# A change to a kernel

A Trainium2 kernel in raw Bass. Each change is traced through the code before it is run; then its result is given, and at the end why.

## The inputs

From the reference program:

~~~python
kernel_name = 'mk_cond_resid_d2_seqx_r8_66e575'
~~~

The reference program's inputs, by name, type and shape:

~~~text
x: float32 [8, 128, 512]
itok_B_0_15: int32 [8]
itok_Bx16_0_63: int32 [8, 16]
itok_B_207_1644: int32 [8]
L0_cond_weight: float32 [16, 512, 512]
L1_cond_Wq: float32 [4096, 512]
L1_cond_Wk: float32 [1024, 512]
L1_cond_Wv: float32 [1024, 512]
L1_cond_Wo: float32 [512, 4096]
L1_cond_q_norm_w: float32 [128]
L1_cond_k_norm_w: float32 [128]
L1_cond_k_cache: float32 [64, 32, 8, 128]
L1_cond_v_cache: float32 [64, 32, 8, 128]
~~~

## The kernel

This version passes the check below. Parts that the changes do not touch are left out, as marked.

~~~python
from contextlib import ExitStack
import numpy as np
import concourse.bass as bass
from concourse import mybir
F32 = mybir.dt.float32
F32R = mybir.dt.float32r
BF16 = mybir.dt.bfloat16
F16 = mybir.dt.float16
I32 = mybir.dt.int32
ALU = mybir.AluOpType
ACT = mybir.ActivationFunctionType
P = 128
NB = 8
NK = 8
G = 4
HID = 512
D = 128
NT = 4
# ... lines 19 to 21 left out
NU = NB * NK
EPS = 1e-6
WC = 512
NWC = 10
NWS = 13
# ... lines 27 to 40 left out
NA = 12
LAST = NU - 1
# ... lines 43 to 57 left out
def at_period(table, period, slot=None):
    found = []
    for hk in range(NK):
# ... lines 61 to 73 left out
def build(nc, x, xt, lw, wall, kv, ids_lens, table, pages, qkw, consts, iota, out):
    with ExitStack() as ctx:
# ... lines 76 to 85 left out
        acc = sb("acc", [P, NB, HID])
        wh = sb("wh", [P, NWS * WC], F32R)
        wl = sb("wl", [P, NWS * WC], F32R)
# ... lines 89 to 92 left out
        iot = sb("iot", [NB, NT * P], F16)
# ... lines 94 to 100 left out
        qh = sb("qh", [P, 2, G * P], F32R)
        ql = sb("ql", [P, 2, G * P], F32R)
        kh = sb("kh", [P, 2, KEYS], F32R)
        kl = sb("kl", [P, 2, KEYS], F32R)
        vh = sb("vh", [P, 2, NT, D], F32R)
        vl = sb("vl", [P, 2, NT, D], F32R)
        vnh = sb("vnh", [P, 3, D], F32R)
        vnl = sb("vnl", [P, 3, D], F32R)
        pr = sb("pr", [P, 2 * G, KEYS])
        turned = sb("turned", [P, 5, G * P], F16)
        pth = sb("pth", [P, 3, G * P], F32R)
        ptl = sb("ptl", [P, 3, G * P], F32R)
        oh = sb("oh", [P, G * P], F32R)
        ol = sb("ol", [P, G * P], F32R)
# ... lines 115 to 125 left out
        tabb = sb("tabb", [P, NB * NT], I32)
# ... lines 127 to 132 left out
        tabf = sb("tabf", [P, NB * NT])
        kidx = sb("kidx", [P, NB * NT], I32)
# ... lines 135 to 137 left out
        qkw_s = acc[:, NB - 4, 0:2 * D]
# ... lines 139 to 141 left out
        sn = acc[:, NB - 2, :].rearrange("p (b f) -> p b f", b=NB)
        cs = acc[:, NB - 3, :].rearrange("p (b f) -> p b f", b=NB)
# ... lines 144 to 149 left out
        rawv = [raw[:, 2 * HID * n + HID:2 * HID * (n + 1)].rearrange("p (t d) -> p t d", t=NT)
# ... lines 151 to 158 left out
        S = pb("S", [P, 2, 512])
        T = pb("T", [P, 2, 512])
        O = pb("O", [P, 512])
        Q = pb("Q", [P, 512])
        KV = pb("KV", [P, 512])
        Y = pb("Y", [P, 512])
# ... lines 165 to 169 left out
        d_out = sem("d_out")
# ... lines 171 to 185 left out
        p_q, p_kv, p_qt, p_kt, p_s, p_t, p_pv, p_y = (
            sem("p_q"), sem("p_kv"), sem("p_qt"), sem("p_kt"), sem("p_s"), sem("p_t"), sem("p_pv"),
            sem("p_y"))
        a_sqk, a_vn, a_sqq, a_exp, a_kc, a_kn, a_q, a_p, a_o = (
            sem("a_sqk"), sem("a_vn"), sem("a_sqq"), sem("a_exp"), sem("a_kc"), sem("a_kn"),
            sem("a_q"), sem("a_p"), sem("a_o"))
        v_max, v_rc, v_qm1, v_qm2, v_km, v_vn, v_kadd = (
            sem("v_max"), sem("v_rc"), sem("v_qm1"), sem("v_qm2"), sem("v_km"), sem("v_vn"),
            sem("v_kadd"))
        v_kn, v_q, v_p, v_o, v_y = sem("v_kn"), sem("v_q"), sem("v_p"), sem("v_o"), sem("v_y")
        g_vhi, g_vlo, g_kc, g_qadd, g_var, g_rst, g_norm = (
            sem("g_vhi"), sem("g_vlo"), sem("g_kc"), sem("g_qadd"), sem("g_var"), sem("g_rst"),
            sem("g_norm"))
        v_sm, a_f1, v_f2, g_pl = sem("v_sm"), sem("a_f1"), sem("v_f2"), sem("g_pl")
        a_norm, v_norm = sem("a_norm"), sem("v_norm")
        copy = nc.dram_tensor("cache_rows", (2 * NK, NB, NPG, PSZ * D), F32, kind="Internal").ap()
        mask_rows = nc.dram_tensor("mask_rows", (NB, NT * P), BF16, kind="Internal").ap()
        kt_regs = [nc.sync.alloc_register(f"page{j}") for j in range(4)]
        id_reg = nc.sync.alloc_register("id")
        copy_regs = [nc.scalar.alloc_register(f"copied{j}") for j in range(8)]
        def bc(src, n):
            return src.unsqueeze(0).broadcast_to([P, n])
        def slot(u, g):
            return (u % 2) * G + g if u < NA else (G * (u - NA) + g) % RING
        def lower16(u, g):
            return pr[:, slot(u, g), 0:KEYS // 2].bitcast(F16)
        def turned_at(u, t):
            if u == LAST:
                return S[:, t - 2, :] if t in (2, 3) else T[:, t % 2, :]
# ... lines 215 to 222 stand in the diff
            return 16 * ((u - NA) // 2 + 1)
        def load_kt(e, regs, v, t):
            if v >= 2 and t == 0:
                e.wait_ge(g_kc, v - 1)
            first_page = NPG * v + 4 * t
            e.load(regs, page[0:1, first_page:first_page + 4])
            numbers = [e.snap(r, min_val=0, max_val=63) for r in regs]
            for j in range(4):
                k = 4 * t + j
                e.dma_start(
                    rawk[v % 2][:, k * PSZ:(k + 1) * PSZ],
                    kv[1, bass.ds(numbers[j], 1), :].rearrange("a (p n) -> (a p) n", p=P)
                ).then_inc(d_rawk[v % 2], 16)
        def load_k(e, v):
            hk, b = divmod(v, NB)
            if v < NL + NB:
                e.wait_ge(d_copy[b], 16 * NPG)
# ... lines 240 to 245 left out
        def l0_bank(b):
            return Y[:, :] if b <= 3 else KV[:, :]
        def w_cols(hk, c):
            n = (NWC * hk + c) % NWS
            return slice(n * WC, (n + 1) * WC)
# ... lines 251 to 255 left out
        def x_cols(b):
            return slice(b * P, (b + 1) * P)
# ... lines 258 to 261 left out
        def _(e):
            def load_x(b):
# ... lines 264 to 284 left out
                e.dma_start(acc[:, b, :], x[b]).then_inc(d_x[b % 2], 16)
# ... lines 286 to 300 left out
            def load_v(v):
# ... lines 302 to 304 left out
                e.wait_ge(g_vlo, v - 1 if v <= NA else v)
# ... lines 306 to 308 left out
            def turn_upper(u, g):
                if g == 0:
                    if u == NA:
                        e.wait_ge(l_mm, NB)
                    elif u == NA + 1:
                        e.wait_ge(p_t, 5 * NA)
                    else:
                        e.wait_ge(a_p, 5 * (u - 2) + 5)
# ... lines 317 to 319 left out
            def turn_lower(u, g):
                if g == 0:
                    if u == NA:
                        e.wait_ge(l_mm, NB)
                    elif u >= NA + 2:
# ... lines 325 to 328 left out
            def store(w):
                e.wait_ge(v_y, w + 1)
                e.dma_start(out[w % NB], acc[:, w % NB, :]).then_inc(d_out, 16)
# ... lines 332 to 334 left out
            def load_mask(u):
                if u >= 2:
                    e.wait_ge(v_max, 4 * (u - 1))
                e.dma_start(mask[:, u % 2, 0:NT * P], bc(mask_rows[u % NB], NT * P)
# ... lines 339 to 345 left out
            for t in range(2, NT):
                load_kt(e, kt_regs, 0, t)
            e.wait_ge(c_rows, 1)
            e.dma_start(mask_rows, mask[0:NB, 1, 0:NT * P]).then_inc(d_rows, 16)
# ... lines 350 to 353 left out
            for t in range(1, NT):
# ... lines 355 to 357 left out
            for i in range(0, NA):
                if i + 1 >= 2:
                    load_mask(i + 1)
                if i + 2 < NL:
                    for t in range(NT):
                        load_kt(e, kt_regs, i + 2, t)
                else:
                    load_k(e, i + 2)
                if i + 3 < NB:
                    load_x(i + 3)
                if NL <= i + 2 < NA:
                    load_v(i + 2)
                for b, t in copies_of(i):
                    copy_pages(b, t)
                next_weights(i)
            for i in range(NA, NU + 2):
                if NA <= i - 1 < LAST:
                    turn_upper(i - 1, 2)
                    turn_upper(i - 1, 3)
                    turn_lower(i - 1, 2)
# ... lines 378 to 383 stand in the diff
                    copy_pages(b, t)
                if i < LAST:
                    turn_upper(i, 0)
                if i < NU:
                    load_v(i)
                if i < LAST:
                    turn_lower(i, 0)
# ... lines 391 to 400 stand in the diff
                if t == 0:
                    e.wait_ge(c_kidx, 1)
                    if v >= 2:
                        e.wait_ge(g_vlo, v - 1)
                e.indirect_dma_start(
                    out=rawv[v % 2][:, t, :], out_offset=None,
                    in_=kv.rearrange("c a (r d) -> (c a r) d", d=D),
                    in_offset=bass.IndirectOffsetOnAxis(
                        ap=kidx[:, NT * v + t:NT * v + t + 1], axis=0)
                ).then_inc(d_rawv[v % 2], 16)
            def minus(dst, src, hi):
                return e.tensor_tensor(dst, src, hi.bitcast(F32), ALU.subtract)
            def split_w(period, place):
                for hk, c in at_period(LO_POOL, period, place):
                    e.wait_ge(w_hi[c], hk + 1)
                    minus(wl[:, w_cols(hk, c)], w_raw(hk, c), wh[:, w_cols(hk, c)]
# ... lines 417 to 421 left out
            def p_lo(u, t):
# ... lines 423 to 426 left out
                e.wait_ge(p_pv, i - 2)
                if u == NA and t < 3:
                    e.wait_ge(v_p, 5 * NA)
                e.tensor_scalar(ptl[:, i % 3, :], planes[u % 2][1][:, t, :], 1.0 / PS, 1.0,
                                ALU.mult, ALU.mult).then_inc(g_pl, 1)
            def values_hi(u):
# ... lines 433 to 436 left out
                if u >= 2:
                    e.wait_ge(p_pv, 5 * (u - 1))
                e.tensor_scalar(vh[:, u % 2, :, :], rawv[raw_at(u)], 1.0, 1.0, ALU.mult, ALU.mult
                                ).then_inc(g_vhi, 1)
            def values_lo(u):
                e.wait_ge(g_vhi, u + 1)
                minus(vl[:, u % 2, :, :], rawv[raw_at(u)], vh[:, u % 2, :, :]).then_inc(g_vlo, 1)
            def keys_lo(j):
                e.wait_ge(a_kc, j + 1)
                if j >= 2:
                    e.wait_ge(p_s, 4 * (j - 1))
                minus(kl[:, j % 2, 0:512], rawk[raw_at(j)], kh[:, j % 2, 0:512]).then_inc(g_kc, 1)
            def q_sum(j):
                e.wait_ge(v_qm2, j + 1)
                e.tensor_tensor(m1[:, :, :], m1[:, :, :], m2[:, :, :], ALU.add).then_inc(g_qadd, 1)
            def scales(j):
                s = slice(0, G + 1)
                e.wait_ge(a_sqk, j + 1)
                e.wait_ge(a_sqq, j + 1)
                e.tensor_scalar(var[:, j % 2, s], ssq[:, j % 2, s], 1.0, D * EPS, ALU.mult, ALU.add
# ... lines 457 to 460 left out
            def rope_part(n, part):
                src = sn if part < 2 else cs
                wt, scale = ((qw_s, -1.0), (kw_s, ROOT_D))[n]
                half = slice(64 * (part % 2), 64 * (part % 2) + 64)
                dst = tab[:, 2:NB, 2 * n + (part < 2), half]
                wv = wt[:, half].unsqueeze(1).broadcast_to([P, NB - 2, 64])
                e.wait_ge(c_sin if part < 2 else c_cos, 1)
                e.wait_ge(d_small, 16)
                e.tensor_tensor(dst, src[:, 2:NB, :], wv, ALU.mult).then_inc(c_ropew, 1)
                e.wait_ge(c_ropew, {0: 1, 2: 2, 3: 3}[part])
                e.tensor_scalar(dst, dst, -scale if part == 1 else scale, 1.0, ALU.mult,
# ... lines 472 to 477 left out
            e.memset(mask[:, :, NT * P:KEYS], 0.0).then_inc(c_mask_new, 1)
            e.wait_ge(c_mhalf, 1)
            for t in range(NT):
# ... lines 481 to 512 left out
            for i in range(NA + 1, NU + 1):
                j, w = i + 1, i - 1
                nxt = j < NU
# ... lines 516 to 531 left out
        def _(e):
            def rounded(dst, src):
                return e.activation(dst, src, ACT.Copy)
            def split_chunk(hk, c):
                e.wait_ge(d_w[c], 16 * (hk + 1))
                n = NWC * hk + c - NWS
                if n >= 0:
# ... lines 539 to 542 left out
                    elif oc < 6:
                        e.wait_ge(p_kv, u + 1)
                    else:
                        e.wait_ge(p_y, 4 * u + oc - 6 + 1)
                rounded(wh[:, w_cols(hk, c)], w_raw(hk, c)).then_inc(w_hi[c], 1)
            def split_w(period, place):
                for hk, c in at_period(HI_ACT, period, place):
                    split_chunk(hk, c)
            def l0_hi(b):
                e.wait_ge(l_t, b + 1)
                rounded(xh[:, :, x_cols(b)], Q[:, :].rearrange("p (t n) -> p t n", t=4)
                        ).then_inc(l_hi, 1)
            def p_hi(u, t):
                i = 5 * u + t
                if u < NA:
                    e.wait_ge(p_t, i + 1)
                elif u == LAST:
                    e.wait_ge(p_t, 5 * NA + t + 1)
# ... lines 561 to 570 stand in the diff
            def output_hi(o):
                e.wait_ge(p_pv, 5 * o + 5)
# ... lines 573 to 578 stand in the diff
                else:
                    e.wait_ge(d_k[j % 2], 16 * ((j - NL) // 2 + 1))
                if j >= 2:
                    e.wait_ge(p_s, 4 * (j - 1))
                rounded(kh[:, j % 2, 0:512], rawk[raw_at(j)]).then_inc(a_kc, 1)
            def q_squares(j):
                e.wait_ge(v_qm2, j + 1)
                for r in range(G):
                    part = Q[:, r * D:(r + 1) * D]
                    made = e.activation(part, part, ACT.Square, accum_out=ssq[:, j % 2, r:r + 1])
                made.then_inc(a_sqq, 1)
            def k_squares(j):
                e.wait_ge(p_kv, j + 1)
                e.activation(KV[:, 384:512], KV[:, 0:128], ACT.Square,
                             accum_out=ssq[:, j % 2, 4:5]).then_inc(a_sqk, 1)
            def new_v_hi(j):
                if j >= 3:
                    e.wait_ge(p_pv, 5 * (j - 2))
                rounded(vnh[:, j % 3, :], KV[:, 128:256]).then_inc(a_vn, 1)
# ... lines 598 to 610 left out
            def upper_plane(u, g):
                n = u - NA
                e.wait_ge(v_rc, 2 * (NA + n) + g // 2 + 1)
                if n == 0:
                    e.wait_ge(g_kc, NA)
                    e.wait_ge(g_vlo, NA)
# ... lines 617 to 625 left out
            def q_hi(j):
                e.wait_ge(p_qt, j + 1)
                if j >= 2:
                    e.wait_ge(p_s, 4 * (j - 1))
                rounded(qh[:, j % 2, :], T[:, 1, :]).then_inc(a_q, 1)
            def new_k_hi(j):
                e.wait_ge(p_kt, j + 1)
                rounded(kh[:, j % 2, 512:640], KV[:, 256:384]).then_inc(a_kn, 1)
# ... lines 634 to 642 left out
            for g in range(4):
                e.dma_start(tabb[32 * g:32 * g + 32, :],
                            table[g:g + 1, :].broadcast_to([32, NB * NT])).then_inc(d_tab, 16)
# ... lines 646 to 662 left out
            for i in range(-1, NA + 1):
                j, w, o, lb = i + 1, i - 1, i - 2, i + 2
                real, turn = i >= 0, w >= 0
# ... lines 666 to 670 left out
                if real:
# ... lines 672 to 676 left out
                if turn:
                    p_hi(w, 0)
                    p_hi(w, 1)
# ... lines 680 to 682 left out
                if real:
# ... lines 684 to 689 left out
                if turn:
                    p_hi(w, 2)
# ... lines 692 to 694 left out
                if real:
# ... lines 696 to 700 left out
                if turn:
                    p_hi(w, 3)
                    p_hi(w, 4)
                new_k_hi(j)
                if 1 < lb < NB:
                    l0_hi(lb)
                split_w(i, 1)
                if real:
                    exp(i, 3)
                for place in copied[6:8]:
                    copy_page(*place)
            for i in range(NA + 1, NU + 2):
                j, w, o = i + 1, i - 1, i - 2
                real, nxt, turn = i < NU, j < NU, w < NU
                if nxt:
                    keys_hi(j)
                if w < LAST:
                    upper_plane(w, 2)
                    upper_plane(w, 3)
                if real:
# ... lines 721 to 727 stand in the diff
                    new_v_hi(j)
                if real:
                    exp(i, 1)
                split_w(i, 0)
                if nxt:
                    q_hi(j)
                if i + 2 < NU:
                    load_k(e, i + 2)
                if i < LAST:
# ... lines 737 to 750 stand in the diff
                if turn:
                    p_hi(w, 2)
                if nxt:
                    new_k_hi(j)
                if i < LAST:
                    upper_plane(i, 1)
                if turn:
                    p_hi(w, 3)
                if i < LAST:
                    exp(i, 3)
                split_w(i, 1)
                if turn:
                    p_hi(w, 4)
        @block.vector
        def _(e):
            def minus(dst, src, hi):
                return e.tensor_tensor(dst, src, hi.bitcast(F32), ALU.subtract)
            def split_chunk(hk, c):
                e.wait_ge(w_hi[c], hk + 1)
                minus(wl[:, w_cols(hk, c)], w_raw(hk, c), wh[:, w_cols(hk, c)]
# ... lines 771 to 774 left out
            def rope_part(n, part, rest):
                src = sn if part < 2 else cs
                wt, scale = ((qw_s, -1.0), (kw_s, ROOT_D))[n]
                half = slice(64 * (part % 2), 64 * (part % 2) + 64)
                bs = slice(2, NB) if rest else slice(0, 2)
                e.wait_ge(c_sin if part < 2 else c_cos, 1)
                e.wait_ge(d_small, 16)
                e.scalar_tensor_tensor(
                    out=tab[:, bs, 2 * n + (part < 2), half], in0=src[:, bs, :],
                    scalar=-scale if part == 1 else scale,
                    in1=wt[:, half].unsqueeze(1).broadcast_to([P, NB - 2 if rest else 2, 64]),
                    op0=ALU.mult, op1=ALU.mult).then_inc(c_rope, 1)
            def l0_add(b):
                e.wait_ge(l_mm, b + 1)
                e.wait_ge(d_x[b % 2], 16 * (b // 2 + 1))
                e.tensor_tensor(acc[:, b, :], acc[:, b, :], l0_bank(b), ALU.add
                                ).then_inc(l_add, 1)
            def l0_lo(b):
                e.wait_ge(l_hi, b + 1)
                minus(xl[:, :, x_cols(b)], Q[:, :].rearrange("p (t n) -> p t n", t=4),
                      xh[:, :, x_cols(b)]).then_inc(l_lo, 1)
            def key_rows():
# ... lines 797 to 799 left out
                e.tensor_scalar(kidx[:, :], tabf[:, :], 32.0, rowsb[:, 1:2], ALU.mult, ALU.add
                                ).then_inc(c_kidx, 1)
            def largest(u, g):
                if g == 0:
                    if u == 0:
                        e.wait_ge(c_mask_new, 1)
                    e.wait_ge(d_mask[u % 2], 16 * (u // 2 + 1))
                    e.wait_ge(g_rst, u + 1)
                h = G * (u - NA) + g - RING
                if h >= 0:
                    e.wait_ge(d_t2[h // G % 2][h % G], taken(NA + h // G))
                elif u > NA:
                    e.wait_ge(p_t, 5 * NA)
                elif u >= 2 and g == 0:
                    e.wait_ge(p_t, 5 * (u - 1))
                elif u == 1 and g == 0:
                    e.wait_ge(l_mm, 2)
                elif g == 0:
                    e.wait_ge(c_cos, 1)
                e.wait_ge(p_s, 4 * u + g + 1)
                e.tensor_tensor_reduce(
                    pr[:, slot(u, g), :].rearrange("p (a n) -> p a n", a=2), S[:, :, 0:320],
                    mask[:, u % 2, :].rearrange("p (a n) -> p a n", a=2), rst[:, u % 2, g:g + 1], 3e38,
                    ALU.add, ALU.min, nb[:, u % 2, g:g + 1]).then_inc(v_max, 1)
# ... lines 824 to 826 left out
            def scaled_recip(u, half):
                gs = slice(2 * half, 2 * half + 2)
                e.wait_ge(a_exp, 4 * u + gs.stop)
                e.tensor_scalar(sm[:, u % 2, gs], sm[:, u % 2, gs], 1.0 / PS, None,
                                ALU.mult).then_inc(v_sm, 1)
                e.wait_ge(v_sm, 2 * (u - NA) + half + 1)
                e.reciprocal(rc[:, u % 2, gs], sm[:, u % 2, gs]).then_inc(v_rc, 1)
            def norm_last(g):
                e.wait_ge(v_rc, 2 * LAST + 2)
                e.tensor_scalar(pr[:, slot(LAST, g), :], pr[:, slot(LAST, g), :],
                                rc[:, LAST % 2, g:g + 1], None, ALU.mult).then_inc(v_norm, 1)
            def lower_plane(u, g):
                e.wait_ge(a_f1, G * (u - NA) + g + 1)
                e.scalar_tensor_tensor(
                    out=lower16(u, g), in0=pr[:, slot(u, g), :], scalar=rc[:, u % 2, g:g + 1],
                    in1=upper16[:, g, :], op0=ALU.mult, op1=ALU.subtract).then_inc(v_f2, 1)
# ... lines 843 to 854 stand in the diff
                    e.wait_ge(p_qt, j)
                if j in (0, 2):
                    e.wait_ge(c_rope, 4 if j == 0 else ROPE_DVE)
                if j == 2:
                    e.wait_ge(c_ropep, 3)
                e.tensor_tensor(m1[:, :, :], Q[:, :].rearrange("p (r d) -> p r d", r=G),
                                q_part(j, 0), ALU.mult).then_inc(v_qm1, 1)
                if j >= 1:
                    e.wait_ge(g_qadd, j)
                e.tensor_tensor(m2[:, :, :].rearrange("p r (h f) -> p r h f", h=2)[:, :, ::-1, :],
                                Q[:, :].rearrange("p (r h f) -> p r h f", r=G, h=2),
                                q_part(j, 1).rearrange("p r (h f) -> p r h f", h=2), ALU.mult
                                ).then_inc(v_qm2, 1)
            def k_products(j):
                e.wait_ge(a_vn, j + 1)
                if j >= 1:
# ... lines 871 to 873 left out
                e.tensor_tensor(k1[:, :], KV[:, 0:128], tab[:, j % NB, 2, :], ALU.mult)
                e.tensor_tensor(halves(k2[:, :])[:, ::-1, :], halves(KV[:, 0:128]),
                                halves(tab[:, j % NB, 3, :]), ALU.mult).then_inc(v_km, 1)
            def new_v_lo(j):
                e.wait_ge(a_vn, j + 1)
                if j >= 3:
                    e.wait_ge(p_pv, 5 * (j - 2))
                minus(vnl[:, j % 3, :], KV[:, 128:256], vnh[:, j % 3, :]).then_inc(v_vn, 1)
            def k_sum(j):
                e.wait_ge(g_rst, j + 1)
                e.wait_ge(v_km, j + 1)
                e.tensor_tensor_reduce(k1[:, :], k1[:, :], k2[:, :], rst[:, j % 2, 4:5], 3e38,
                                       ALU.add, ALU.min, kmin[:, :]).then_inc(v_kadd, 1)
            def q_lo(j):
                e.wait_ge(a_q, j + 1)
                minus(ql[:, j % 2, :], T[:, 1, :], qh[:, j % 2, :]).then_inc(v_q, 1)
            def new_k_lo(j):
                e.wait_ge(a_kn, j + 1)
                minus(kl[:, j % 2, 512:640], KV[:, 256:384], kh[:, j % 2, 512:640]
                      ).then_inc(v_kn, 1)
            def add_output(o):
# ... lines 895 to 901 stand in the diff
            e.wait_ge(c_lenc, 1)
            e.wait_ge(d_iota, 16)
            e.tensor_scalar(mask[0:NB, 1, 0:NT * P], iot[:, :], lencf[:, 0:1], MASKED, ALU.is_ge,
                            ALU.mult).then_inc(c_rows, 1)
            e.wait_ge(d_ids, 32)
            e.tensor_copy(ilf[:, :], il[:, :]).then_inc(c_ilf, 1)
            e.wait_ge(c_ilf, 1)
            e.tensor_scalar(posf[:, :], lenf, rowsb[:, 0:1], None, ALU.add).then_inc(c_pos, 1)
            e.wait_ge(c_pos, 1)
            for b in range(NB):
                made = e.tensor_scalar(ang[:, b, :], inv_s, posf[:, b:b + 1], None, ALU.mult)
            made.then_inc(c_ang, 1)
            e.wait_ge(c_ang, 1)
            e.tensor_scalar(rnd, ang, float(1.0 / (2 * np.pi)), MAGIC, ALU.mult, ALU.add
                            ).then_inc(c_ang, 1)
            e.wait_ge(c_ang, 2)
            e.tensor_scalar(rnd, rnd, -MAGIC, None, ALU.add).then_inc(c_ang, 1)
            for i, c in enumerate((TWO_PI_1, TWO_PI_2, TWO_PI_3)):
                e.wait_ge(c_ang, 3 + i)
                e.scalar_tensor_tensor(out=ang, in0=rnd, scalar=-c, in1=ang, op0=ALU.mult,
                                       op1=ALU.add).then_inc(c_ang, 1)
# ... lines 923 to 928 left out
            e.tensor_scalar(rnd, rnd, -1.0, HALF_PI, ALU.mult, ALU.add).then_inc(c_ang, 1)
# ... lines 930 to 936 left out
            for part in range(4):
                rope_part(0, part, 0)
            for part in range(4):
                rope_part(1, part, 0)
            for i in range(-1, NA + 1):
                j, w, o, lb = i + 1, i - 1, i - 2, i + 2
                turn = w >= 0
                if o >= 0:
                    output_lo(o)
                if i >= 0:
                    largest(i, 0)
# ... lines 948 to 950 left out
                if turn:
                    p_lo(w, 0)
                if i >= 0:
                    largest(i, 1)
                if turn:
# ... lines 956 to 961 left out
                if i >= 0:
                    largest(i, 2)
                if turn:
# ... lines 965 to 967 left out
                if 0 <= i < NA:
                    recip(i, slice(0, 3))
                if 1 < lb < NB:
                    l0_add(lb)
                if i >= 0:
                    largest(i, 3)
                if i == NA:
                    lower_plane(i, 0)
                if turn:
# ... lines 977 to 985 left out
                if 0 <= i < NA:
                    recip(i, slice(3, 4))
                elif i == NA:
                    lower_plane(i, 1)
                    scaled_recip(i, 1)
                if i == 0:
                    for part in range(4):
                        rope_part(1, part, 1)
                if o >= 0:
                    add_output(o)
            for i in range(NA + 1, NU + 2):
                j, w, o = i + 1, i - 1, i - 2
                real, nxt, turn = i < NU, j < NU, w < NU
                if real:
                    largest(i, 0)
                if w < LAST:
# ... lines 1002 to 1014 stand in the diff
                split_w(i, 0)
                if nxt:
                    new_v_lo(j)
                    k_products(j)
                if i < LAST:
                    scaled_recip(i, 0)
                elif i == LAST:
                    recip(i, slice(0, 2))
                if real:
                    largest(i, 2)
                if nxt:
                    k_sum(j)
                if i < LAST:
                    lower_plane(i, 0)
                if nxt:
                    q_lo(j)
                if real:
                    largest(i, 3)
                if nxt:
                    new_k_lo(j)
                split_w(i, 1)
                if i < LAST:
                    lower_plane(i, 1)
                elif i == LAST:
# ... lines 1039 to 1045 stand in the diff
        def _(e):
            def three(dst, lh, ll, rh, rl, first, last):
                e.matmul(dst, lh, rh, start=first, stop=False)
                e.matmul(dst, lh, rl, start=False, stop=False)
                return e.matmul(dst, ll, rh, start=False, stop=last)
            def four_turned(dst, tiles):
                for i, tile in enumerate(tiles):
                    made = e.transpose(dst[:, i * P:(i + 1) * P], tile, ident[:, :])
                return made
            def l0_part(b, t):
                xs, ws = l0_in(b)
                if t == 0:
                    e.wait_ge(d_xt[b % 2], 16 * (b // 2 + 1))
                    if b >= 4:
                        e.wait_ge(v_vn, b)
                    elif b >= 1:
                        e.wait_ge(l_add, b)
                if b == 0 or t == 0:
                    e.wait_ge(d_lw[b % 2][t], 16 * (b // 2 + 1))
                made = e.matmul(l0_bank(b), xs[:, t, :], ws[:, t, :], start=(t == 0), stop=(t == 3))
                if t == 3:
                    made.then_inc(l_mm, 1)
# ... lines 1068 to 1070 left out
            def l0_turn(b):
                e.wait_ge(l_add, b + 1)
                if b >= 1:
                    e.wait_ge(a_sqq, b)
                four_turned(Q[:, :], [acc[:, b, t * P:(t + 1) * P] for t in range(4)]
                            ).then_inc(l_t, 1)
            def project_q(v):
# ... lines 1078 to 1081 left out
                if v >= 1:
                    e.wait_ge(a_sqq, v)
                for t in range(4):
                    if b == 0:
                        e.wait_ge(w_lo[t], hk + 1)
                    three(Q[:, :], xh[:, t, x_cols(b)], xl[:, t, x_cols(b)], wh[:, w_cols(hk, t)],
                          wl[:, w_cols(hk, t)], t == 0, t == 3).then_inc(p_q, 1)
            def project_kv(v):
# ... lines 1090 to 1093 left out
                if v >= 1:
                    e.wait_ge(v_kn, v)
                for t in range(4):
                    at = w_cols(hk, 4 + t // 2).start + t % 2 * 256
                    ws = slice(at, at + 256)
                    made = three(KV[:, 0:256], xh[:, t, x_cols(b)], xl[:, t, x_cols(b)], wh[:, ws],
                                 wl[:, ws], t == 0, t == 3)
                made.then_inc(p_kv, 1)
            def scores(u, g):
                qs = slice(g * P, (g + 1) * P)
                def part(l, r, first, last):
                    for a in range(2):
                        made = e.matmul(S[:, a, 0:320], l[:, u % 2, qs],
                                        r[:, u % 2, 320 * a:320 * a + 320], start=first, stop=last)
                    return made
                if g == 0:
                    e.wait_ge(a_q, u + 1)
                    e.wait_ge(a_kn, u + 1)
                if u or g:
                    e.wait_ge(v_max, 4 * u + g)
                part(qh, kh, True, False)
                if g == 0:
                    e.wait_ge(g_kc, u + 1)
                    e.wait_ge(v_kn, u + 1)
                part(qh, kl, False, False)
                if g == 0:
                    e.wait_ge(v_q, u + 1)
                part(ql, kh, False, True).then_inc(p_s, 1)
            def turn_p(u, t):
                if t == 0:
                    e.wait_ge(g_norm, 4 * u + 4)
                if t < 2 and u >= 1:
                    e.wait_ge(v_p, 5 * (u - 1) + 4 + t)
                elif t in (2, 3):
                    e.wait_ge(v_p, 5 * u + t if t == 3 else 5 * u + 1)
                elif t == 4:
                    e.wait_ge(v_q, u + 3)
                four_turned(T[:, T_BANK[t], :], [pr[:, slot(u, g), t * P:(t + 1) * P]
                                                 for g in range(G)]).then_inc(p_t, 1)
            def turn_last(t):
                if t == 0:
                    e.wait_ge(a_norm, 2)
                    e.wait_ge(v_norm, 2)
                elif t == 1:
                    e.wait_ge(v_q, NU)
                elif t == 2:
                    e.wait_ge(v_max, 4 * NU)
                elif t == 4:
                    e.wait_ge(v_p, 5 * NA + 1)
                four_turned(turned_at(LAST, t),
                            [pr[:, slot(LAST, g), t * P:(t + 1) * P] for g in range(G)]
                            ).then_inc(p_t, 1)
            def times_v(u, t):
                i = 5 * u + t
# ... lines 1148 to 1181 stand in the diff
                e.wait_ge(g_qadd, v + 1)
                if v > NA + 1:
                    e.wait_ge(v_q, v)
                    if v == NA + 2:
                        e.wait_ge(v_p, 5 * NA)
                elif v >= 2:
                    e.wait_ge(v_p, 5 * (v - 2) + 2)
                four_turned(T[:, 1, :], [m1[:, r, :] for r in range(G)]).then_inc(p_qt, 1)
            def turn_k(v):
                e.wait_ge(v_kadd, v + 1)
                if 3 <= v < NB - 1:
                    e.wait_ge(l_add, v + 2)
                e.transpose(KV[:, 256:384], k1[:, :], ident[:, :]).then_inc(p_kt, 1)
            e.wait_ge(c_ident, 1)
            for _ in range(N_WARM):
                e.transpose(T[:, 1, 0:P], ident[:, :], ident[:, :])
            l0_product(0)
            l0_turn(0)
            for i in range(-1, NA + 1):
                j, w, o, lb = i + 1, i - 1, i - 2, i + 2
                turn, last = w >= 0, o >= 0
                if i >= 0:
                    scores(i, 0)
                if i == 0:
                    l0_turn(1)
                    scores(0, 1)
                project_q(j)
                if turn:
                    turn_p(w, 0)
                    turn_p(w, 1)
                if i > 0:
                    scores(i, 1)
# ... lines 1214 to 1217 left out
                elif lb == 2:
                    l0_product(2)
                if turn:
                    times_v(w, 0)
                if last:
                    project_o(o, 0)
                if i >= 0:
                    scores(i, 2)
                if turn:
# ... lines 1227 to 1231 left out
                if turn:
                    times_v(w, 1)
                if last:
                    project_o(o, 1)
                if 2 < lb < NB:
                    l0_product(lb)
                if i >= 0:
                    scores(i, 3)
                if turn:
                    turn_p(w, 3)
                    turn_p(w, 4)
                turn_k(j)
                if 1 < lb < NB:
                    l0_turn(lb)
                if turn:
                    times_v(w, 2)
                if last:
                    project_o(o, 2)
                if turn:
                    times_v(w, 3)
                if last:
                    project_o(o, 3)
                if turn:
                    times_v(w, 4)
            for i in range(NA + 1, NU):
                j, w, o = i + 1, i - 1, i - 2
                nxt = j < NU
# ... lines 1259 to 1270 stand in the diff
                for r in range(G if nxt else 2):
                    project_o(o, r)
                scores(i, 3)
                if nxt:
                    turn_k(j)
                else:
                    project_o(o, 2)
                    project_o(o, 3)
                for t in range(3):
                    times_v(w, t)
            turn_last(0)
            turn_last(1)
            times_v(LAST - 1, 3)
# ... lines 1284 to 1298 stand in the diff
    import concourse.bacc as bacc
    from concourse.bass_utils import run_bass_kernel_spmd
    c = np.ascontiguousarray
    x = np.asarray(x)
    wq, wk, wv, wo = (np.asarray(w) for w in (L1_cond_Wq, L1_cond_Wk, L1_cond_Wv, L1_cond_Wo))
    def by_head(w, n):
        return w.reshape(NK, n, 4, P).transpose(0, 3, 2, 1)
    wq_h = by_head(wq, 512).reshape(NK, P, 2048)
    wkv_h = np.concatenate([by_head(wk, 128), by_head(wv, 128)], axis=3).reshape(NK, P, 1024)
    wo_h = wo.reshape(HID, NK, G, D).transpose(1, 3, 2, 0).reshape(NK, P, 2048)
    inv = (np.float32(1.0) / np.float32(10000.0) ** (np.arange(0, D, 2, dtype=np.float32) /
                                                    np.float32(D))).astype(np.float32)
    p = np.arange(P)
    consts = np.concatenate([np.stack([p, p % 32, p], axis=1), np.broadcast_to(inv, (P, 64))],
                            axis=1).astype(np.float32)
    iota = np.broadcast_to(np.arange(NT * P, dtype=np.float16), (NB, NT * P))
    arrays = {
# ... lines 1316 to 1319 left out
        "kv": c(np.stack([np.asarray(L1_cond_v_cache).transpose(2, 0, 1, 3).reshape(NK, 64, PSZ * D),
                          np.asarray(L1_cond_k_cache).transpose(2, 0, 3, 1).reshape(NK, 64, PSZ * D)], axis=1
                         ).reshape(2 * NK, 64, PSZ * D)),
        "ids_lens": c(np.concatenate([np.asarray(itok_B_0_15), np.asarray(itok_B_207_1644)])),
        "table": c(np.asarray(itok_Bx16_0_63).reshape(NB * NT, 4).transpose(1, 0)),
# ... lines 1325 to 1342 left out
~~~

## The check

Each version is built for the chip and then run in the instruction-level simulator with its race detector on. The run must end, and the outputs must be finite and agree with the reference within bounds. A version can fail by a data race, a semaphore race, a deadlock, NaN or inf, wrong values, a read of memory that it has not written, or a refusal by the build. The simulator fills memory that was never written with NaN and refuses most reads of bytes that still belong to an earlier tile.

## Change 1, to the kernel above

~~~diff
--- before.py
+++ after.py
@@ -215,8 +215,12 @@
             return T[:, T_BANK[t], :]
         def o_bank(u):
             return Q[:, :] if u == LAST else O[:, :]
-        def y_bank(u):
-            return KV[:, :] if u == LAST else Y[:, :]
+        def p_place(parts, u, t):
+            if u == LAST and t >= 3:
+                return (qh, ql)[parts][:, t - 3, :]
+            return (pth, ptl)[parts][:, (5 * u + t) % 3, :]
+        def last_y(half):
+            return KV[:, 0:256] if half == 0 else O[:, 256:512]
         def raw_at(u):
             return u % 2 if u < NA else 0
         def taken(u):
@@ -378,6 +382,8 @@
                     turn_lower(i - 1, 3)
                 if i + 1 < NU:
                     load_mask(i + 1)
+                if i - 3 >= NU - NB:
+                    store(i - 3)
                 if i == NA:
                     load_k(e, i + 2)
                 for b, t in copies_of(i):
@@ -391,10 +397,11 @@
                     turn_upper(i, 1)
                     turn_lower(i, 1)
                 next_weights(i)
-                if i - 3 >= NU - NB:
-                    store(i - 3)
-            store(NU - 1)
-            e.wait_ge(d_out, 16 * NB)
+            for half in range(2):
+                e.wait_ge(v_y, NU + half)
+                e.dma_start(out[NB - 1, :, 256 * half:256 * half + 256],
+                            acc[:, NB - 1, 256 * half:256 * half + 256]).then_inc(d_out, 16)
+            e.wait_ge(d_out, 16 * (NB + 1))
         @block.gpsimd
         def _(e):
             def gather_v(v, t):
@@ -561,10 +568,12 @@
                 elif t == 0:
                     for g in range(G):
                         e.wait_ge(d_t1[u % 2][g], taken(u))
-                if i >= 3:
+                if u == LAST and t >= 3:
+                    e.wait_ge(p_s, 4 * (u + t - 3))
+                elif i >= 3:
                     e.wait_ge(p_pv, i - 2)
                 if u < NA or u == LAST:
-                    rounded(pth[:, i % 3, :], turned_at(u, t)).then_inc(a_p, 1)
+                    rounded(p_place(0, u, t), turned_at(u, t)).then_inc(a_p, 1)
                 else:
                     e.activation(pth[:, i % 3, :], planes[u % 2][0][:, t, :], ACT.Copy,
                                  scale=1.0 / PS).then_inc(a_p, 1)
@@ -573,6 +582,12 @@
                 if o >= 1:
                     e.wait_ge(p_y, 4 * o)
                 rounded(oh[:, :], o_bank(o)).then_inc(a_o, 1)
+            def last_output_hi(half):
+                e.wait_ge(p_pv, 5 * LAST + 1 + half)
+                if half == 0:
+                    e.wait_ge(p_y, 4 * LAST)
+                part = slice(256 * half, 256 * half + 256)
+                rounded(oh[:, part], o_bank(LAST)[:, part]).then_inc(a_o, 1)
             def keys_hi(j):
                 if j < NL:
                     e.wait_ge(d_rawk[j % 2], 256 * (j // 2 + 1))
@@ -721,7 +736,10 @@
                     exp(i, 0)
                 if nxt:
                     q_squares(j)
-                if w != LAST:
+                if o == LAST:
+                    last_output_hi(0)
+                    last_output_hi(1)
+                elif w != LAST:
                     output_hi(o)
                 if nxt:
                     k_squares(j)
@@ -737,14 +755,16 @@
                     upper_plane(i, 0)
                 elif i == LAST:
                     norm_last(0)
+                    p_hi(w, 0)
                     exp(i, 2)
                     norm_last(1)
+                    p_hi(w, 1)
                     exp(i, 3)
-                if turn:
+                if turn and i != LAST:
                     p_hi(w, 0)
                 if w == LAST:
                     output_hi(w - 1)
-                if turn:
+                if turn and i != LAST:
                     p_hi(w, 1)
                 if i < LAST:
                     exp(i, 2)
@@ -843,12 +863,21 @@
             def p_lo(u, t):
                 i = 5 * u + t
                 e.wait_ge(a_p, i + 1)
-                minus(ptl[:, i % 3, :], turned_at(u, t), pth[:, i % 3, :]).then_inc(v_p, 1)
+                minus(p_place(1, u, t), turned_at(u, t), p_place(0, u, t)).then_inc(v_p, 1)
             def q_part(v, which):
                 return tab[:, v % NB, which, :].unsqueeze(1).broadcast_to([P, G, D])
             def output_lo(o):
                 e.wait_ge(a_o, o + 1)
                 minus(ol[:, :], o_bank(o), oh[:, :]).then_inc(v_o, 1)
+            def last_output_lo(half):
+                e.wait_ge(a_o, NU + half)
+                part = slice(256 * half, 256 * half + 256)
+                minus(ol[:, part], o_bank(LAST)[:, part], oh[:, part]).then_inc(v_o, 1)
+            def last_add(half):
+                e.wait_ge(p_y, 4 * LAST + 1 + half)
+                part = slice(256 * half, 256 * half + 256)
+                e.tensor_tensor(acc[:, NB - 1, part], acc[:, NB - 1, part], last_y(half), ALU.add
+                                ).then_inc(v_y, 1)
             def q_products(j):
                 e.wait_ge(p_q, 4 * j + 4)
                 if j >= 1:
@@ -895,7 +924,7 @@
                 e.wait_ge(p_y, 4 * o + 4)
                 if o < NB:
                     e.wait_ge(l_t, o + 1)
-                e.tensor_tensor(acc[:, o % NB, :], acc[:, o % NB, :], y_bank(o), ALU.add
+                e.tensor_tensor(acc[:, o % NB, :], acc[:, o % NB, :], Y[:, :], ALU.add
                                 ).then_inc(v_y, 1)
             e.wait_ge(d_lenc, 16)
             e.tensor_copy(lencf[:, :], lenc[:, :]).then_inc(c_lenc, 1)
@@ -1002,13 +1031,16 @@
                     lower_plane(w, 2)
                 if nxt:
                     q_products(j)
+                if i == LAST:
+                    largest(i, 1)
                 if w < LAST:
                     lower_plane(w, 3)
-                if real:
+                if i < LAST:
                     largest(i, 1)
                 if w == LAST:
                     p_lo(w, 0)
-                output_lo(o)
+                if o < LAST:
+                    output_lo(o)
                 if w == LAST:
                     for t in range(1, 5):
                         p_lo(w, t)
@@ -1039,7 +1071,14 @@
                     recip(i, slice(2, 4))
                     norm_last(2)
                     norm_last(3)
-                add_output(o)
+                if w == LAST:
+                    last_output_lo(0)
+                    last_output_lo(1)
+                if o < LAST:
+                    add_output(o)
+                else:
+                    last_add(0)
+                    last_add(1)
                 if i < LAST:
                     scaled_recip(i, 1)
         @block.tensor
@@ -1148,34 +1187,52 @@
                 if t == 0:
                     e.wait_ge(g_vlo, u + 1)
                     e.wait_ge(v_vn, u + 1)
-                    if u == LAST:
-                        e.wait_ge(a_sqq, NU)
-                    elif u >= 1:
+                    if u >= 1:
                         e.wait_ge(v_o, u)
                 if u < NA:
                     e.wait_ge(v_p, i + 1)
-                elif u == LAST:
-                    e.wait_ge(v_p, 5 * NA + t + 1)
                 else:
                     e.wait_ge(a_p, i + 1)
                     e.wait_ge(g_pl, i + 1 - 5 * NA)
                 hi = vh[:, u % 2, t, :] if t < NT else vnh[:, u % 3, :]
                 lo = vl[:, u % 2, t, :] if t < NT else vnl[:, u % 3, :]
-                three(o_bank(u), hi, lo, pth[:, i % 3, :], ptl[:, i % 3, :], t == 0, t == 4
+                three(O[:, :], hi, lo, pth[:, i % 3, :], ptl[:, i % 3, :], t == 0, t == 4
                       ).then_inc(p_pv, 1)
+            def last_times_v(t, half):
+                u, part = LAST, slice(256 * half, 256 * half + 256)
+                if t == 0 and half == 0:
+                    e.wait_ge(g_vlo, NU)
+                    e.wait_ge(v_vn, NU)
+                    e.wait_ge(a_sqq, NU)
+                if half == 0:
+                    e.wait_ge(v_p, 5 * NA + t + 1)
+                hi = vh[:, u % 2, t, :] if t < NT else vnh[:, u % 3, :]
+                lo = vl[:, u % 2, t, :] if t < NT else vnl[:, u % 3, :]
+                made = three(o_bank(u)[:, part], hi, lo, p_place(0, u, t)[:, part],
+                             p_place(1, u, t)[:, part], t == 0, t == 4)
+                if t == 4:
+                    made.then_inc(p_pv, 1)
+            def last_project(r, half):
+                if r == 0 and half == 0:
+                    e.wait_ge(v_kn, NU)
+                if r in (0, 2) and half == 0:
+                    e.wait_ge(v_o, NU + r // 2)
+                hi, lo = w_cols(NK - 1, 6 + r).start + 256 * half, w_cols(NK - 1, 6 + r).start + 256 * half
+                made = three(last_y(half), oh[:, r * P:(r + 1) * P], ol[:, r * P:(r + 1) * P],
+                             wh[:, hi:hi + 256], wl[:, lo:lo + 256], r == 0, r == 3)
+                if r == 3:
+                    made.then_inc(p_y, 1)
             def project_o(u, r):
                 hk = u // NB
                 if r == 0:
                     e.wait_ge(v_o, u + 1)
-                    if u == LAST:
-                        e.wait_ge(v_kn, NU)
-                    elif u >= 1:
+                    if u >= 1:
                         e.wait_ge(v_y, u)
                     elif NB > 3:
                         e.wait_ge(l_add, 4)
                 if u % NB == 0:
                     e.wait_ge(w_lo[6 + r], hk + 1)
-                three(y_bank(u), oh[:, r * P:(r + 1) * P], ol[:, r * P:(r + 1) * P],
+                three(Y[:, :], oh[:, r * P:(r + 1) * P], ol[:, r * P:(r + 1) * P],
                       wh[:, w_cols(hk, 6 + r)], wl[:, w_cols(hk, 6 + r)], r == 0, r == 3
                       ).then_inc(p_y, 1)
             def turn_q(v):
@@ -1259,12 +1316,14 @@
                 scores(i, 0)
                 if nxt:
                     project_q(j)
-                scores(i, 1)
+                    scores(i, 1)
                 if o >= NA:
                     times_v(o, 3)
                     times_v(o, 4)
                 if nxt:
                     project_kv(j)
+                else:
+                    scores(i, 1)
                 scores(i, 2)
                 if nxt:
                     turn_q(j)
@@ -1284,15 +1343,21 @@
             times_v(LAST - 1, 4)
             turn_last(2)
             turn_last(3)
-            times_v(LAST, 0)
+            last_times_v(0, 0)
             project_o(LAST - 1, 0)
-            times_v(LAST, 1)
+            last_times_v(1, 0)
             turn_last(4)
             for r in range(1, G):
                 project_o(LAST - 1, r)
-                times_v(LAST, r + 1)
-            for r in range(G):
-                project_o(LAST, r)
+                last_times_v(r + 1, 0)
+            for t in range(5):
+                last_times_v(t, 1)
+            for r in range(2):
+                for half in range(2):
+                    last_project(r, half)
+            for half in range(2):
+                for r in range(2, G):
+                    last_project(r, half)
 def kernel(x, itok_B_0_15, itok_Bx16_0_63, itok_B_207_1644, L0_cond_weight, L1_cond_Wq, L1_cond_Wk,
            L1_cond_Wv, L1_cond_Wo, L1_cond_q_norm_w, L1_cond_k_norm_w, L1_cond_k_cache,
            L1_cond_v_cache):
~~~

### Trace

1. The diff, hunk by hunk (NU = 64, LAST = 63, NA = 12).
- `y_bank` goes. `p_place` puts tiles t = 3, 4 of unit 63 in `qh`/`ql` slots 0, 1. `last_y` is `KV[:, 0:256]` or `O[:, 256:512]`.
- Sync: `store(i - 3)` moves earlier in the trip.
- Sync: the last store splits into halves on `v_y` 64, 65; the `d_out` wait becomes 144.
- Scalar `p_hi`: for unit 63, t >= 3, waits on `p_s` in place of `p_pv` and writes `p_place(0, ...)`.
- Scalar `last_output_hi(half)`: reads half of `Q`, writes half of `oh`, waits on `p_pv`, `p_y`, increments `a_o`.
- Scalar loop: both halves are called at o == 63; `p_hi(62, 0)` and `p_hi(62, 1)` move earlier.
- Vector: `p_lo` uses `p_place`; `last_output_lo` reads half of `Q`; `last_add` reads `last_y`.
- Vector: `add_output` reads `Y`; `largest(63, 1)` moves earlier; the last calls are placed.
- Tensor: `times_v` loses its LAST branches; `last_times_v` writes halves of `Q`; `last_project` writes `last_y`; `project_o` writes `Y`.
- Tensor: `scores(63, 1)` moves later; the tail is reordered.

2. `p_pv` counts. Units 0 to 62 give 5 each, 315 in all. `last_times_v` increments only `if t == 4`, so half 0 gives 316 and half 1 gives 317. `last_output_hi` waits for `5 * LAST + 1 + half` = 316, 317, which match. `p_hi(63, t)` for t = 0, 1, 2 has i = 315, 316, 317 and waits for 313, 314, 315, all from unit 62. Its slots are 0, 1, 2, last read by `times_v(62, 2)`, `(62, 3)`, `(62, 4)` with i = 312, 313, 314, whose increments are exactly 313, 314, 315. No printed wait asks for more than 317.

3. Are `qh`/`ql` free when tiles 3 and 4 land there? For t = 3 the wait is `p_s >= 4 * 63` = 252, the end of `scores(62, 3)`, the last reader of slot 62 % 2 = 0. For t = 4 it is `4 * 64` = 256, the end of `scores(63, 3)`, the last reader of slot 1. `p_lo` writes `ql` after `a_p >= i + 1`, which follows those waits. The earlier writer `q_lo(63)` is covered because `scores(63, 0)` waited for `v_q >= 64`. The shape is [128, 512] in F32R, as for `pth`. `last_times_v` reads them after `v_p >= 61 + t`; for t = 4 that is 65, so half 1 inherits all five tiles.

4. `a_o`, `v_o`, `p_y`, `v_y`, `d_out`. Units 0 to 62 give 63 on `a_o`, `v_o` and `v_y`; the halves give 64 and 65. `last_output_lo` waits `a_o >= NU + half` = 64, 65. `last_project` waits `v_o >= 64` at r = 0 and 65 at r = 2, matching columns 0:256 and 256:512 of `oh`/`ol`. `p_y` is 252 after unit 62, then 253, 254, the values `last_add` waits for. Sync stores units 56 to 62 (i = 59 to 65), seven DMAs, plus two halves: 9 × 16 = 144 = `16 * (NB + 1)`.

5. Deadlock in the tail? Vector at i = 64 runs `p_lo(63, 0)`, `output_lo(62)`, `p_lo(63, 1..4)`, `last_output_lo(0)`, `last_output_lo(1)`, then `add_output(62)`. These need `a_o` 64, 65, hence `p_pv` 316, 317 and `p_y` 252. Tensor reaches those needing only `v_p` up to 65, `v_o >= 63` and `v_y >= 62`; the last comes from `add_output(61)` at i = 63. `last_project` needs `v_o` and `v_kn` only, not `v_y`. On Scalar at i = 63, `p_hi(62, 0)` waits `p_pv >= 308` and `p_hi(62, 1)` waits 309; the second is `times_v(61, 3)`, which now precedes `scores(63, 1)` and needs `a_p` values from trip 62. The moved store waits `v_y >= i - 2`, from Vector trip i − 1, which needs no later Sync instruction among the printed lines. No cycle appears.

6. Accumulation bits in `Q`. Half 0 runs t = 0 to 4 into columns 0:256 and closes. Half 1 then starts with `start=True`. The Trainium skill, page "PSUM — Partial Sum Buffer", states that such a matmul clears the written-bits of the whole bank but leaves the data. Half 0 receives no further matmul, so its sum stays. In `last_project` the two interleaved groups sit in separate tensors, `KV` and `O`, each a full 2 KiB bank, so neither start disturbs the other.

7. Are `KV[:, 0:256]` and `O[:, 256:512]` free? `KV` is guarded by `e.wait_ge(v_kn, NU)`; `new_k_lo(63)` is Vector's last `KV` read and follows `a_kn`, Scalar's last. `O` was last read by `output_hi(62)` and `output_lo(62)` (`v_o` = 63), and `v_o >= 64` at the first `last_project` comes later. `last_add(0)` reads `KV` while TensorE still writes `O`, a different bank. Both are closed.

8. Does anything read bank `Q` while TensorE still writes it? The Tensor tail is `last_times_v(4, 0)`, which increments `p_pv` to 316, followed at once by `for t in range(5): last_times_v(t, 1)`. With half = 1 neither `if t == 0 and half == 0` nor `if half == 0` holds, so these 15 matmuls into `Q[:, 256:512]` carry no wait. Scalar's `last_output_hi(0)` waits for `p_pv >= 316` and `p_y >= 252` only; `project_o(62, 3)` precedes `last_times_v(4, 0)`, so both are met at 316. It then reads `Q[:, 0:256]` on all 128 partitions. `Q` is [128, 512] fp32, 2048 bytes a partition, one bank. The Trainium skill, page "PSUM — Partial Sum Buffer", states that two engines on one bank and quadrant collide even at disjoint columns, and that guarding must be by bank, not by address. No semaphore orders this read against the half 1 writes in either direction. This is a bank conflict.

9. Further pairs in `Q`. `last_output_lo(0)` reads `Q[:, 0:256]` after `a_o >= 64` alone, so it is unordered against the half 1 matmuls. It is also unordered against `last_output_hi(1)`, which reads `Q[:, 256:512]` on Scalar after `p_pv >= 317`; the same page counts a read against a read by two engines as a collision.

10. Weighing. Counts, slots, shapes and accumulation groups agree, and no deadlock shows. The missing order of step 8 holds on every schedule, since it is a property of the waits, and it comes first: the Scalar read of `Q[:, 0:256]` against TensorE writes to `Q[:, 256:512]`. The pairs of step 9 follow. The bytes are disjoint, so a detector working by address alone would let the version through with right values. The check names PSUM bank conflicts among its races, so the forecast is a data race on bank `Q`.

Verdict before the run: it fails with a data race (chance of passing: 24 in 100).

### Result

The version failed with a data race.

~~~text
PsumBankConflict: PSUM bank conflict (core 0): Activation READ(Q) and the earlier PE WRITE(Q) both use PSUM bank 5, partitions 0-31, and nothing orders them: the earlier instruction is PE instruction #5481 and engine Activation is only synchronized with PE instructions through #5466.
Prior Instruction I-20526 :  PE Matmult out=[dt.float32@Q_set+256:[[512, 128], [1, 256]]] in=[dt.float32r@qh_set+768:[[1024, 128], [1, 256]], dt.float32r@vnl_set:[[384, 128], [1, 128]]] start_tensor_calc=False stop_tensor_calc=True tile_size=(128, 128) tile_position=(0, 0)  update:S[p_pv]++1
Current Instruction I-9557 : ACT Activation wait:S[p_y]>=252 out=[dt.float32r@oh_set:[[512, 128], [1, 256]]] in=[dt.float32@Q_set:[[512, 128], [1, 256]], 0, 1, 0] func=ActivationFunctionType.Copy  update:S[a_o]++1
~~~

## Trying a fix

Step 8 found this: the Activation READ is `last_output_hi(0)`, waiting `S[p_y]>=252`; the PE WRITE at `Q_set+256`, reading `qh_set+768`, is `last_times_v(4, 1)`. Step 9's two pairs share bank 5. Giving half 1 its own bank, drained `T[:, 1, :]`, cures all three.

~~~diff
--- before.py
+++ after.py
@@ -214,6 +214,6 @@
                 return S[:, t - 2, :] if t in (2, 3) else T[:, t % 2, :]
             return T[:, T_BANK[t], :]
-        def o_bank(u):
-            return Q[:, :] if u == LAST else O[:, :]
+        def o_bank(u, half=0):
+            return (Q[:, :], T[:, 1, :])[half] if u == LAST else O[:, :]
         def p_place(parts, u, t):
             if u == LAST and t >= 3:
@@ -588,5 +588,5 @@
                     e.wait_ge(p_y, 4 * LAST)
                 part = slice(256 * half, 256 * half + 256)
-                rounded(oh[:, part], o_bank(LAST)[:, part]).then_inc(a_o, 1)
+                rounded(oh[:, part], o_bank(LAST, half)[:, part]).then_inc(a_o, 1)
             def keys_hi(j):
                 if j < NL:
@@ -873,5 +873,5 @@
                 e.wait_ge(a_o, NU + half)
                 part = slice(256 * half, 256 * half + 256)
-                minus(ol[:, part], o_bank(LAST)[:, part], oh[:, part]).then_inc(v_o, 1)
+                minus(ol[:, part], o_bank(LAST, half)[:, part], oh[:, part]).then_inc(v_o, 1)
             def last_add(half):
                 e.wait_ge(p_y, 4 * LAST + 1 + half)
@@ -1209,5 +1209,5 @@
                 hi = vh[:, u % 2, t, :] if t < NT else vnh[:, u % 3, :]
                 lo = vl[:, u % 2, t, :] if t < NT else vnl[:, u % 3, :]
-                made = three(o_bank(u)[:, part], hi, lo, p_place(0, u, t)[:, part],
+                made = three(o_bank(u, half)[:, part], hi, lo, p_place(0, u, t)[:, part],
                              p_place(1, u, t)[:, part], t == 0, t == 4)
                 if t == 4:
~~~

Half 0 stays in `Q` and half 1 moves to the second bank of `T`, so no two engines share a bank there. That bank's last readers are `p_hi(63, 1)` and `p_lo(63, 1)`; `last_times_v(1, 0)` waits `v_p >= 62`, after both. Tile 4 uses `T[:, 0, :]`. No allocation or count changes. The remaining risk is a fault in the last projections or stores that the first stop hid; their printed waits agree, so a pass is likely. Chance of passing: 88 in 100.

The patched version passed the check.

The run confirms that the patched version ends without a race and with values within bounds; it was not run on a chip. The patch cures the fault and keeps the split and its overlap, giving up only the one shared output bank. "no two engines share a bank there" is false: all three engines still use each bank, in order through `p_pv` and `a_o`. `S[:, 1, :]`, drained at `v_p` 64, would also do.

## Why change 1 failed

The rule comes from the Trainium skill, page "PSUM — Partial Sum Buffer": two engines on one bank and quadrant must be ordered, even at disjoint columns. In the original kernel, `output_hi` waited for `p_pv >= 5 * o + 5`, after the last write of that unit's output to its bank.

A chip would be harmed wherever the accesses overlap: that page reports a collision error and wrong data for such a read (not run here).

The trace in hindsight. Step 8 decided it, by the right cause.

Step 5 holds one false claim: "needing only `v_p` up to 65, `v_o >= 63` and `v_y >= 62`". The tail also waits on `a_norm` 2, `v_norm` 2, `v_q` 64, `v_max` 256, `g_vlo` 64, `v_vn` 64, `a_sqq` 64, and on `a_p` and `g_pl` for unit 62. Its no-cycle finding covered printed lines alone; the patched version keeps these waits and ends.

Step 10 holds one false claim: "The check names PSUM bank conflicts among its races". The printed check lists a data race and a semaphore race and does not mention PSUM banks. The result settles that step's doubt: in PSUM the detector works by bank and partitions, not by address alone. The failing run stopped before it could report the pairs of step 9; the patch puts the two sides of each in different banks.

To carry over. When a change splits a matmul output into column halves so that one half is read while the other is still computed, check which PSUM bank each half lies in. Column halves in one bank lie in the same quadrants, so every access by one engine must be ordered against those of the others, two reads included: the reader waits for the last write of the other half, or that half's writes wait for the reader, and reads by two engines must be ordered against each other too. Separate banks remove the conflict between the halves; within each half, the read must still wait for the write.
